# A change to a kernel

A Trainium2 kernel in Tile for eight cores. Each change is traced through the code before it is run; then its result is given, and at the end why.

## The inputs

From the reference program:

~~~python
kernel_name = 'mk_adaln_d1_jaxref_r8_443441'
~~~

The reference program's inputs, by name, type and shape, before any split over the cores:

~~~text
L0_attn_hidden_states: bfloat16 [8, 512, 128]
L0_attn_Wq: bfloat16 [128, 1024]
L0_attn_Wk: bfloat16 [128, 1024]
L0_attn_Wv: bfloat16 [128, 1024]
L0_attn_Wo: bfloat16 [1024, 128]
L0_attn_rel_bias: bfloat16 [32, 16]
L0_ffn_Wg: bfloat16 [8, 128]
L0_ffn_W1: bfloat16 [8, 352, 128]
L0_ffn_W2: bfloat16 [8, 352, 128]
L0_ffn_W3: bfloat16 [8, 128, 352]
L0_c: bfloat16 [8, 128]
L0_wmod: bfloat16 [128, 768]
~~~

## The kernel

This version passes the check below.

~~~python
import ml_dtypes
import numpy as np
from concourse import mybir
import concourse.bass as bass
F = mybir.dt.float32
FR = mybir.dt.float32r
BF = mybir.dt.bfloat16
U32 = mybir.dt.uint32
A = mybir.AluOpType
AF = mybir.ActivationFunctionType
AX = mybir.AxisListType
S, D, H, DK, E, HID = 512, 128, 16, 64, 8, 352
NB, MAXD = 32, 128
SHIFT = 20.0
NEARW = 474
H0 = (0, 128, 224)
GL = 601
RL = 1023
def input_shard_spec():
    ax = ("core_a", "core_b", "hbm")
    return {"L0_attn_hidden_states": (ax, None, None), "L0_c": (ax, None)}
def _bucket(rp):
    rp = np.asarray(rp)
    nb = NB // 2
    ret = (rp > 0).astype(np.int32) * nb
    a = np.abs(rp)
    me = nb // 2
    f = np.maximum(a, 1).astype(np.float32)
    large = me + (np.log(f / np.float32(me)) / np.float32(np.log(MAXD / me)) * np.float32(nb - me)).astype(np.int32)
    large = np.minimum(large, nb - 1)
    return ret + np.where(a < me, a, large)
def _consts():
    n = np.arange(GL)
    oh = np.zeros((NB, GL), np.float32)
    oh[_bucket(383 - n), n] += 1.0
    oh[15] -= 1.0
    dl = np.zeros((NB, 128), np.float32)
    dl[31] += 1.0
    dl[15] -= 1.0
    rel = np.concatenate([oh, dl], 1)
    sel = np.zeros((E, E, 128), np.float32)
    for e in range(E):
        sel[e, e] = 1.0
    return rel, sel.reshape(E, E * 128), np.eye(128, dtype=np.float32)
EBW = {
    0: {0: (0, 218), 1: (0, 256), 2: (0, 256), 3: None},
    1: {0: None, 1: (0, 90), 2: (0, 218), 3: (0, 256)},
}
def kernel(tc, ins, outs):
    nc = tc.nc
    rel_np, sel_np, eye_np = _consts()
    rel_d = nc.inline_tensor(rel_np.astype(ml_dtypes.bfloat16), name="c_rel")
    eye_d = nc.inline_tensor(eye_np, name="c_eye")
    rel2 = np.zeros((NB, RL), np.float32)
    rel2[_bucket(S - 1 - np.arange(RL)), np.arange(RL)] = 1.0
    rel2_d = nc.inline_tensor(rel2, name="c_rel2")
    bex = nc.dram_tensor("bias_rows", [8, 2, 128, RL - 127], F)
    rscr = nc.dram_tensor("r_scratch", [H, RL], F)
    gscr = nc.dram_tensor("g_scratch", [H, GL], F)
    x_in, c_in = ins["L0_attn_hidden_states"], ins["L0_c"]
    PE, ACT, DVE, POOL = (
        mybir.EngineType.PE,
        mybir.EngineType.Activation,
        mybir.EngineType.DVE,
        mybir.EngineType.Pool,
    )
    with tc.sbuf_pool(name="sb", bufs=1) as sb, tc.sbuf_pool(name="wk", bufs=1) as wk, tc.sbuf_pool(
        name="nz", bufs=2
    ) as nz, tc.sbuf_pool(name="fw", bufs=3) as fw, tc.psum_pool(
        name="ps", bufs=1
    ) as ps, tc.sbuf_pool(name="ebp", bufs=3) as ebp, tc.sbuf_pool(name="pp", bufs=5) as pp:
        SP = mybir.EngineType.SP
        EVERY = {PE, ACT, DVE, POOL, SP}
        pro = tc.manual_schedule(engines=EVERY)
        pro.__enter__()
        c_b = sb.tile([128, 1], BF, name="c_b")
        nc.scalar.dma_start(c_b[:], c_in[0:1, :].rearrange("o d -> d o"))
        x_b = sb.tile([128, 4, 128], BF, name="x_b")
        nc.sync.dma_start(x_b[:].rearrange("p (h c) d -> p h c d", h=2), x_in[0].rearrange("(h p c) d -> p h c d", h=2, c=2))
        wmod_b = sb.tile([128, 768], BF, name="wmod_b")
        nc.scalar.dma_start(wmod_b[:], ins["L0_wmod"][:, :])
        nc.scalar.preload_act_table_set("silu_and_others")
        eye = sb.tile([128, 128], F, name="eye")
        nc.sync.dma_start(eye[:], eye_d[:, :])
        relc = sb.tile([NB, GL + 128], BF, name="relc")
        nc.gpsimd.dma_start(relc[:], rel_d[:, :])
        rb_b = sb.tile([NB, H], BF, name="rb_b")
        nc.gpsimd.dma_start(rb_b[:], ins["L0_attn_rel_bias"][:, :])
        wq = sb.tile([128, 1024], BF, name="wq")
        nc.sync.dma_start(wq[:], ins["L0_attn_Wq"][:, :])
        wkk = sb.tile([128, 1024], BF, name="wkk")
        nc.sync.dma_start(wkk[:], ins["L0_attn_Wk"][:, :])
        wv = sb.tile([128, 1024], FR, name="wv")
        nc.gpsimd.dma_start(wv[:], ins["L0_attn_Wv"][:, :])
        warm = sb.tile([128, S], BF, name="warm")
        nc.vector.memset(warm[:], 0.0)
        shiftc = sb.tile([128, 1], F, name="shiftc")
        nc.vector.memset(shiftc[:], -SHIFT)
        epsc = sb.tile([128, 1], F, name="epsc")
        nc.vector.memset(epsc[:], 1e-5)
        nhalf = sb.tile([128, 2], F, name="nhalf")
        nc.vector.memset(nhalf[:], -0.5)
        addc = sb.tile([128, 4], F, name="addc")
        nc.vector.memset(addc[:, 0:4:2], 0.0)
        nc.vector.memset(addc[:, 1:4:2], 1.0)
        vt = sb.tile([128, 4, 8, 3, 64], FR, name="vt")
        nc.gpsimd.memset(vt[:, :, :, 1, :].bitcast(F), 1.0)
        iot = sb.tile([128, 2, E], F, name="iot")
        for e in range(E):
            nc.gpsimd.memset(iot[:, :, e], float(e))
        modv = sb.tile([128, 4], F, name="modv")
        gB = sb.tile([128, 128], F, name="gB")
        gB0 = sb.tile([128, 128], F, name="gB0")
        clow = sb.tile([128, H], F, name="clow")
        ot = sb.tile([128, 8, S], FR, name="ot")
        x2 = sb.tile([128, 4, 128], F, name="x2")
        def gtile(shape, name, dt=F):
            return ps.tile(shape, dt, name=name, tag="g", bufs=3)
        def htile(h, shape, name):
            return ps.tile(shape, F, name=name, tag="m") if h else gtile(shape, name)
        wps = ps.tile([128, S], F, name="wps", tag="m")
        def warmup(n):
            for _ in range(n):
                nc.tensor.matmul(wps[:], warm[:, 0:128], warm[:], start=True, stop=True)
        def filler(n, t=None):
            t = t or ps.tile([128, S], F, name="fil", tag="m")
            for _ in range(n):
                nc.tensor.matmul(t[:], warm[:, 0:128], warm[:], start=True, stop=True)
        sc = wk.tile([128, 1], F, name="sc")
        nc.scalar.activation(sc[:], c_b[:], AF.Silu)
        nc.scalar.preload_act_table_set("natural_log_exp_and_others")
        scp = wk.tile([128, 2], BF, name="scp")
        nc.vector.tensor_copy(scp[:, 0:1], sc[:])
        st = wk.tile([128, 4, 6], F, name="st")
        mv = wk.tile([128, 4, 2], F, name="mv")
        for c in range(4):
            nc.vector.bn_stats(st[:, c, :], x_b[:, c, :])
        nc.vector.tensor_tensor(scp[:, 1:2], sc[:], scp[:, 0:1], op=A.subtract)
        for c in range(4):
            nc.vector.bn_aggr(mv[:, c, :], st[:, c, :])
        rs = wk.tile([128, 4], F, name="rs")
        nc.scalar.activation(rs[:], mv[:, :, 1], AF.Ln, bias=epsc[:, 0:1])
        rstd = wk.tile([128, 4], F, name="rstd")
        nc.scalar.activation(rstd[:], rs[:], AF.Exp, scale=-0.5)
        rb = wk.tile([NB, H], F, name="rb")
        nc.vector.tensor_copy(rb[:], rb_b[:])
        warmup(9)
        gsb = wk.tile([H, GL], F, name="gsb")
        halves = ((0, 301), (301, GL))
        gps = [gtile([H, 301], "gps") for _ in halves]
        mp = gtile([128, 512], "mp")
        for n, i in enumerate((0, 1, 3, 4)):
            for k in range(2):
                nc.tensor.matmul(
                    mp[:, n : n + 1], wmod_b[:, i * 128 : (i + 1) * 128], scp[:, k : k + 1], start=(k == 0), stop=(k == 1)
                )
        for g, (lo, hi) in zip(gps, halves):
            nc.tensor.matmul(g[:, 0 : hi - lo], rb_b[:], relc[:, lo:hi], start=True, stop=True)
            nc.scalar.activation(gsb[:, lo:hi], g[:, 0 : hi - lo], AF.Exp)
        nc.sync.dma_start(gscr[:, :], gsb[:])
        xh = wk.tile([128, 4, 128], F, name="xh", tag="xh")
        h32 = wk.tile([128, S], F, name="h32", tag="h32")
        hh = sb.tile([128, S], BF, name="hh")
        hl = sb.tile([128, S], BF, name="hl")
        hhr = sb.tile([128, S], BF, name="hhr")
        hlr = sb.tile([128, S], BF, name="hlr")
        hr = sb.tile([128, S], FR, name="hr")
        hTs = []
        for c in range(4):
            nc.vector.tensor_scalar(xh[:, c, :], x_b[:, c, :], mv[:, c, 0:1], rstd[:, c : c + 1], op0=A.subtract, op1=A.mult)
            if c == 1:
                nc.vector.tensor_tensor(modv[:], mp[:, 0:4], addc[:], op=A.add)
            if c % 2 == 0:
                hTs.append(gtile([128, 256], "hT"))
            nc.tensor.transpose(hTs[-1][:, c % 2 * 128 : c % 2 * 128 + 128], xh[:, c, :], eye[:])
        for h in range(2):
            cols = slice(h * 256, h * 256 + 256)
            nc.scalar.activation(
                h32[:, cols].rearrange("d (p c) -> d c p", c=2),
                hTs[h][:].rearrange("d (c p) -> d c p", c=2),
                AF.Identity,
                bias=modv[:, 0:1],
                scale=modv[:, 1:2],
            )
            nc.vector.tensor_copy(hh[:, cols], h32[:, cols])
            nc.vector.tensor_tensor(hl[:, cols], h32[:, cols], hh[:, cols], op=A.subtract)
        warmup(4)
        nc.scalar.copy(hhr[:], hh[:, ::-1])
        nc.vector.tensor_copy(hlr[:], hl[:, ::-1])
        nc.gpsimd.tensor_copy(hr[:], h32[:, ::-1])
        vtc = sb.tile([128, 2, 8, 2, 64], FR, name="vtc")
        def low_table():
            mp2 = htile(1, [128, H], "mp2")
            nc.tensor.matmul(mp2[:], relc[:, GL : GL + 128], rb_b[:], start=True, stop=True)
            nc.scalar.activation(clow[:], mp2[:], AF.Exp)
            for a in range(2):
                nc.gpsimd.tensor_copy(
                    vtc[:, a, :, 1 - a, :],
                    clow[:].rearrange("p (i a) -> p a i", a=2)[:, a, :].unsqueeze(2).to_broadcast([128, 8, 64]),
                )
        gaT = sb.tile([128, 1], F, name="gaT")
        scB = wk.tile([128, 2, 128], BF, name="scB", tag="scB")
        def gate_rows():
            for k in range(2):
                nc.gpsimd.tensor_copy(scB[:, k, :], scp[:, k : k + 1].to_broadcast([128, 128]))
        def gate_vectors():
            mp3 = gtile([128, 129], "mp3")
            for k in range(2):
                nc.tensor.matmul(
                    mp3[:, 0:128], scB[:, k, :], wmod_b[:, 5 * 128 : 6 * 128], start=(k == 0), stop=(k == 1), skip_group_check=True
                )
            for k in range(2):
                nc.tensor.matmul(
                    mp3[:, 128:129], wmod_b[:, 2 * 128 : 3 * 128], scp[:, k : k + 1], start=False, stop=(k == 1), skip_group_check=True
                )
            sg2 = wk.tile([128, 129], F, name="sg2")
            nc.vector.tensor_scalar(sg2[:], mp3[:], 0.0, 2.0, op0=A.is_ge, op1=A.mult)
            gn_ = wk.tile([128, 129], F, name="gn_")
            nc.vector.tensor_scalar(gn_[:], mp3[:], -1.0, 0.25, op0=A.mult, op1=A.max)
            nc.vector.tensor_tensor(gn_[:], gn_[:], mp3[:], op=A.max)
            nc.vector.scalar_tensor_tensor(gB[:], sg2[:, 0:128], -1.0, gn_[:, 0:128], op0=A.add, op1=A.mult)
            nc.vector.scalar_tensor_tensor(gaT[:], sg2[:, 128:129], -1.0, gn_[:, 128:129], op0=A.add, op1=A.mult)
        def load_eb(i):
            t = ebp.tile([128, 2, NEARW], F, name="eb")
            g0 = gscr[2 * i : 2 * i + 2, :]
            nc.sync.dma_start(t[:], bass.AP(tensor=g0.tensor, offset=g0.offset, ap=[[1, 128], [GL, 2], [1, NEARW]]))
            return t
        wo_b = sb.tile([128, 8, 128], BF, name="wo_b")
        wg_b = sb.tile([E, 128], BF, name="wg_b")
        w3t = sb.tile([128, 3, E, 128], BF, name="w3t")
        w1t = sb.tile([128, E * HID], BF, name="w1t")
        w2t = sb.tile([128, E * HID], BF, name="w2t")
        wo_r = sb.tile([128, 8, 128], FR, name="wo_r")
        wgf = wk.tile([E, 128], F, name="wgf")
        sel8 = wk.tile([8, 4, 2, 64], FR, name="sel8", tag="h32")
        zr = wk.tile([8, 2, 64], F, name="zr")
        def late_loads(n):
            if n == 2:
                nc.sync.dma_start(wo_b[:], ins["L0_attn_Wo"].rearrange("(c p) d -> p c d", p=128))
                nc.sync.dma_start(wg_b[:], ins["L0_ffn_Wg"][:, :])
            if n == 4:
                for u, h0 in enumerate(H0):
                    nc.sync.dma_start_transpose(
                        w3t[:, u, :, :].rearrange("p e d -> p (e d)"),
                        ins["L0_ffn_W3"].rearrange("e d h -> (e d) h")[:, h0 : h0 + 128],
                    )
            if n == 6:
                nc.sync.dma_start_transpose(w1t[:, 0 : E * HID], ins["L0_ffn_W1"].rearrange("e h d -> (e h) d"))
            if n == 8:
                nc.sync.dma_start_transpose(w2t[:, 0 : E * HID], ins["L0_ffn_W2"].rearrange("e h d -> (e h) d"))
        def late_prep(n):
            if n == 2:
                gate_rows()
            if n == 3:
                nc.gpsimd.tensor_copy(wgf[:], wg_b[:])
                nc.gpsimd.memset(onec[:], 1.0)
            if n == 6:
                nc.gpsimd.tensor_copy(gB0[:], gB[:])
                nc.gpsimd.memset(gB0[0 : H0[1] + 128 - H0[2], :], 0.0)
            if n == 12:
                for a in range(2):
                    nc.gpsimd.tensor_copy(
                        sel8[:, :, a, :], eye[0:8, a * 4 : a * 4 + 4].unsqueeze(2).to_broadcast([8, 4, 64])
                    )
            if n == 8:
                nc.gpsimd.tensor_copy(wo_r[:, 0:4, :], wo_b[:, 0:4, :])
            if n == 9:
                nc.gpsimd.tensor_copy(wo_r[:, 4:8, :], wo_b[:, 4:8, :])
        qk_hi = sb.tile([128, 8, 2, S], BF, name="qk_hi")
        qk_lo = sb.tile([128, 8, 2, S], BF, name="qk_lo")
        NQ = S // 2
        def proj_qk(i):
            for m, (w, hs_) in enumerate(((wq, (hh, hl)), (wkk, (hhr, hlr)))):
                pj = gtile([128, S], "prj") if i else psa.tile([128, S], F, name="prj0", tag="sp", bufs=2)
                for n in range(2):
                    nc.tensor.matmul(pj[:], w[:, i * 128 : (i + 1) * 128], hs_[n][:], start=(n == 0), stop=(n == 1))
                nc.scalar.copy(qk_hi[:, i, m, :], pj[:])
                nc.vector.tensor_tensor(qk_lo[:, i, m, :], pj[:], qk_hi[:, i, m, :], op=A.subtract)
        def proj_v(j, half):
            pj = htile(j == 3 and half == 0, [128, S], "prv")
            rev = slice((3 - j) * 128, (4 - j) * 128)
            nc.tensor.matmul(pj[:], hr[:, rev], wv[:, half * 512 : (half + 1) * 512], start=True, stop=True)
            srcv = pj[:].rearrange("p (h u d) -> p h u d", u=2, d=64)
            dst = vt[:, j, half * 4 : half * 4 + 4, 0:3:2, :]
            if j % 2:
                nc.vector.tensor_copy(dst, srcv)
            else:
                nc.scalar.copy(dst, srcv)
            if j == 3:
                hs_ = slice(half * 4, half * 4 + 4)
                for a in range(2):
                    nc.gpsimd.tensor_tensor(
                        vtc[:, a, hs_, a, :],
                        vt[:, 3, hs_, 2 * a, :].bitcast(F),
                        clow[:].rearrange("p (i a) -> p a i", a=2)[:, a, hs_].unsqueeze(2).to_broadcast([128, 4, 64]),
                        op=A.mult,
                    )
        Ps, pvt, ozt = {}, {}, {}
        later = []
        JU = {0: ((0, 1), (2, 3)), 1: ((1, 2), (3, 0))}
        def scores(s, u):
            h, i = s
            q0 = h * NQ
            sp = psa.tile([128, 2, 2, NQ], F, name="sp", tag="sp", bufs=2)
            P = pp.tile([128, 2, 2, NQ], FR, name="P")
            for g, j in enumerate(JU[h][u]):
                for n, (kk, qq) in enumerate(((qk_hi, qk_hi), (qk_lo, qk_hi), (qk_hi, qk_lo))):
                    for a in range(2):
                        r = slice(a * 64, a * 64 + 64)
                        nc.tensor.matmul(
                            sp[:, a, g, :],
                            kk[r, i, 1, (3 - j) * 128 : (4 - j) * 128],
                            qq[r, i, 0, q0 : q0 + NQ],
                            start=(n == 0 and g == 0),
                            stop=(n == 2),
                            skip_group_check=True,
                        )
            nc.scalar.activation(P[:], sp[:], AF.Exp, bias=shiftc[:, 0:1], scale=0.25)
            for g, j in enumerate(JU[h][u]):
                if EBW[h][j]:
                    w = EBW[h][j][1]
                    m0 = q0 - 128 * j + 256
                    args = (P[:, :, g, 0:w], P[:, :, g, 0:w].bitcast(F), ebs[s][:, :, m0 : m0 + w])
                    if (h, j) in ((0, 1), (1, 3)) or (s, j) == ((1, 7), 2):
                        later.append((u, args))
                    else:
                        nc.gpsimd.tensor_tensor(*args, op=A.mult)
            Ps[s, u] = P
        def late_mults(us=(0, 1)):
            for u, args in later:
                if u in us:
                    nc.vector.tensor_tensor(*args, op=A.mult)
            later[:] = [x for x in later if x[0] not in us]
        def pv(s):
            h, i = s
            t = gtile([128, 2, NQ], "pv") if s == SL[15] else ps.tile([128, 2, NQ], F, name="pv", tag="m")
            for u in range(2):
                P = Ps.pop((s, u))
                for g, j in enumerate(JU[h][u]):
                    for a in range(2):
                        nc.tensor.matmul(
                            t[:, a, :],
                            (vtc[:, a, i, :, :] if (h, j) == (0, 3) else vt[:, j, i, a : a + 2, :]).rearrange("p u d -> p (u d)"),
                            P[:, a, g, :],
                            start=(u == 0 and g == 0 and a == 0),
                            stop=(u == 1 and g == 1),
                            skip_group_check=True,
                        )
            pvt[s] = t
        def slot_no(s):
            return s[0] * 8 + s[1]
        def evac(s):
            t = pvt.pop(s)
            k = slot_no(s)
            if k % 2 == 0:
                ozt[k // 2] = nz.tile([128, 2, 2, NQ], F, name="oz", bufs=2)
            oz = ozt[k // 2]
            if k == 15:
                nc.scalar.copy(oz[:, k % 2], t[:])
            else:
                nc.vector.tensor_copy(oz[:, k % 2], t[:])
            for dst in ("zr", "zc") if k >= 14 else ("zc",):
                for a in range(2):
                    z = 64 - a * 64
                    row = oz[z : z + 1, k % 2, a, :].rearrange("o (x y) -> o x y", x=4)
                    if dst == "zr":
                        nc.sync.dma_start(zr[a * 4 : a * 4 + 4, k - 14, :], row)
                    else:
                        nc.sync.dma_start(zc[k * 8 + a * 4 : k * 8 + a * 4 + 4, :], row)
        zris = []
        def recip(k):
            if not zris:
                zris.append(wk.tile([8, 2, 64], FR, name="zri", tag="scB"))
            zri = zris[0]
            with nc.allow_low_precision(reason="fp32r matmul operand"):
                nc.vector.reciprocal(zri[:, k - 14, :], zr[:, k - 14, :])
        def spread(k):
            rz = ps.tile([128, 4, NQ // 4], F, name="rz", tag="m")
            for x in range(4):
                nc.tensor.matmul(
                    rz[:, x, :],
                    sel8[:, x, :, :].rearrange("p a d -> p (a d)"),
                    zris[0][:, k - 14, :],
                    start=(x == 0),
                    stop=True,
                    skip_group_check=True,
                )
            inv = rz[:].rearrange("p x y -> p (x y)")
            if k == 15:
                norm_scale(k, inv)
            else:
                rs14 = nz.tile([128, 2, NQ], F, name="lnz", bufs=2)
                nc.scalar.copy(rs14[:, 0, :], inv)
                norm_scale(k, rs14[:, 0, :], nc.gpsimd)
        def norm_scale(k, rz, eng=None):
            h, i = SL[k]
            oz = ozt[k // 2]
            for a in range(2):
                r = slice(a * 64, a * 64 + 64)
                (eng or nc.vector).tensor_tensor(
                    ot[r, i, h * NQ : (h + 1) * NQ].rearrange("k (c p) -> k p c", c=2),
                    oz[r, k % 2, a, :].rearrange("k (p c) -> k p c", c=2),
                    rz[r, :].rearrange("k (p c) -> k p c", c=2),
                    op=A.mult,
                )
        lnzs = {}
        def norm_ln(k):
            oz = ozt[k // 2]
            lnz = nz.tile([128, 2, NQ], F, name="lnz", bufs=2)
            for a in range(2):
                o, z = a * 64, 64 - a * 64
                nc.scalar.activation(lnz[o : o + 64, :, :], oz[z : z + 64, :, a, :], AF.Ln)
            lnzs[k] = lnz
        def norm_exp(k):
            nc.scalar.activation(lnzs[k][:], lnzs[k][:], AF.Exp, scale=-1.0)
        def norm_pair_scale(k):
            for j in range(2):
                norm_scale(k + j, lnzs[k][:, j, :])
        zc = sb.tile([128, NQ // 4], F, name="zc")
        okz = sb.tile([128, 1], F, name="okz")
        okb = sb.tile([H, 1], F, name="okb")
        onec = sb.tile([128, 1], F, name="onec")
        flag = sb.tile([1, 1], mybir.dt.int32, name="flag")
        def in_range(ok, src, lo, hi, shape, name, tag):
            g1 = wk.tile(shape, F, name=name, tag=tag)
            nc.vector.tensor_scalar(g1[:], src[:], lo, None, op0=A.is_ge)
            nc.vector.scalar_tensor_tensor(g1[:], src[:], hi, g1[:], op0=A.is_le, op1=A.mult)
            nc.vector.tensor_reduce(ok[:], g1[:], axis=AX.X, op=A.min)
        def bias_check():
            in_range(okb, gsb, float(np.exp(-30.0)), float(np.exp(30.0)), [H, GL], "gbs", "xh")
        def z_check():
            in_range(okz, zc, 2.0**-60, 2.0**60, [128, NQ // 4], "gzs", "gzs")
        def z_count():
            t = htile(1, [1, 1], "cnt")
            nc.tensor.matmul(t[:], okz[:], onec[:], start=True, stop=False)
            nc.tensor.matmul(t[:], okb[:], onec[0:H, :], start=False, stop=True)
            nc.vector.tensor_scalar(flag[:], t[:], 128.0 + H - 0.5, None, op0=A.is_lt)
        aos = {}
        def wo_part(h, lo, hi):
            if lo == 0:
                aos[h] = gtile([128, NQ], "ao")
            ao = aos[h]
            for i in range(lo, hi):
                nc.tensor.matmul(ao[:], wo_r[:, i, :], ot[:, i, h * NQ : (h + 1) * NQ], start=(i == 0), stop=(i == 7))
        def wo_done(h):
            ao = aos[h]
            aoT = nz.tile([128, NQ], F, name="tmp", tag="tmp")
            if h:
                nc.scalar.activation(aoT[:], ao[:], AF.Identity, scale=gaT[:, 0:1])
            else:
                nc.vector.tensor_scalar(aoT[:], ao[:], gaT[:, 0:1], None, op0=A.mult)
            aos[h] = aoT
        def wo_mm(h):
            wo_part(h, 0, 8)
            wo_done(h)
        h2f = sb.tile([128, S], F, name="h2f")
        h2b = sb.tile([128, S], BF, name="h2b")
        wgT = wk.tile([128, E], F, name="wgT")
        def wg_prep():
            t = gtile([128, E], "wgp")
            nc.tensor.transpose(t[:], wgf[:], eye[0:E, 0:E])
            nc.vector.tensor_copy(wgT[:], t[:])
        xh2s, lns = {}, {}
        wts = sb.tile([128, 4, E], F, name="wts")
        def ln2_a(h):
            aoT = aos.pop(h)
            cs = slice(2 * h, 2 * h + 2)
            at = htile(h, [128, 2, 128], "at")
            for c in range(2):
                nc.tensor.transpose(at[:, c, :], aoT[:, c * 128 : (c + 1) * 128], eye[:])
            nc.vector.tensor_tensor(x2[:, cs, :], at[:], x_b[:, cs, :], op=A.add)
            st = nz.tile([128, 2, 6], F, name="st2")
            for c in range(2):
                nc.vector.bn_stats(st[:, c, :], x2[:, 2 * h + c, :])
            lns[h] = st
        def ln2_s(h):
            st = lns[h]
            mv = nz.tile([128, 2, 2], F, name="mv2")
            for c in range(2):
                nc.vector.bn_aggr(mv[:, c, :], st[:, c, :])
            rs = nz.tile([128, 2], F, name="rs2")
            nc.vector.tensor_scalar(rs[:], mv[:, :, 1], 1e-5, None, op0=A.add)
            rstd = nz.tile([128, 2], F, name="rstd2")
            lns[h] = (mv, rs, rstd)
        def ln2_r(h, act=False):
            mv, rs, rstd = lns[h]
            if act:
                nc.scalar.activation(rs[:], rs[:], AF.Ln)
                nc.scalar.activation(rstd[:], rs[:], AF.Exp, scale=-0.5)
            else:
                nc.gpsimd.tensor_tensor(rstd[:], rs[:], nhalf[:], op=A.pow)
        def ln2_x(h):
            mv, rs, rstd = lns.pop(h)
            xh2 = nz.tile([128, 2, 128], F, name="xh2", bufs=1)
            for c in range(2):
                nc.vector.tensor_scalar(
                    xh2[:, c, :], x2[:, 2 * h + c, :], mv[:, c, 0:1], rstd[:, c : c + 1], op0=A.subtract, op1=A.mult
                )
            xh2s[h] = xh2
        def ln2_b(h):
            xh2 = xh2s.pop(h)
            t = htile(h, [128, NQ], "hT2")
            for c in range(2):
                nc.tensor.transpose(t[:, c * 128 : (c + 1) * 128], xh2[:, c, :], eye[:])
            hs_ = slice(h * NQ, (h + 1) * NQ)
            if h:
                nc.scalar.activation(h2f[:, hs_], t[:], AF.Identity, bias=modv[:, 2:3], scale=modv[:, 3:4])
            else:
                nc.vector.tensor_scalar(h2f[:, hs_], t[:], modv[:, 3:4], modv[:, 2:3], op0=A.mult, op1=A.add)
            (nc.gpsimd if h else nc.vector).tensor_copy(h2b[:, hs_], h2f[:, hs_])
        rts, rbs = {}, {}
        def router_a(h):
            t = gtile([128, 2, E], "scp2")
            for c in range(2):
                nc.tensor.matmul(
                    t[:, c, :], h2f[:, h * NQ + c * 128 : h * NQ + (c + 1) * 128], wgT[:], start=True, stop=True
                )
            rts[h] = t
        def router_b(h):
            t = rts.pop(h)
            scs = nz.tile([128, 2, E], F, name="scs")
            nc.vector.tensor_copy(scs[:], t[:])
            m8 = nz.tile([128, 2, 8], F, name="m8")
            i8 = nz.tile([128, 2, 8], U32, name="i8")
            for c in range(2):
                nc.vector.max(m8[:, c, :], scs[:, c, :])
            for c in range(2):
                nc.vector.max_index(i8[:, c, :], m8[:, c, :], scs[:, c, :])
            rbs[h] = (scs, i8)
        def router_c(h):
            scs, i8 = rbs.pop(h)
            idf = nz.tile([128, 2, 2], F, name="idf")
            nc.gpsimd.tensor_copy(idf[:], i8[:, :, 0:2])
            mk0 = nz.tile([128, 2, E], F, name="mk0")
            mk1 = nz.tile([128, 2, E], F, name="mk1")
            nc.vector.tensor_tensor(mk0[:], iot[:], idf[:, :, 0:1].to_broadcast([128, 2, E]), op=A.is_equal)
            nc.vector.tensor_tensor(mk1[:], iot[:], idf[:, :, 1:2].to_broadcast([128, 2, E]), op=A.is_equal)
            mk = nz.tile([128, 2, E], F, name="mk")
            nc.gpsimd.tensor_tensor(mk[:], mk0[:], mk1[:], op=A.add)
            nc.gpsimd.tensor_tensor(wts[:, 2 * h : 2 * h + 2, :], mk[:], scs[:], op=A.mult)
        chunks = [(e, u, h0) for e in range(E) for u, h0 in enumerate(H0)]
        sgs, acts, ys = {}, {}, {}
        def gate(h, k):
            fine = (h, k) == (1, 11)
            gt = pf.tile([128, 2, NQ], F, name="gt", tag="gt", bufs=2)
            for n in range(2):
                e, u, h0 = chunks[2 * k + n]
                col = e * HID + h0
                nc.tensor.matmul(
                    gt[:, n, :], w1t[:, col : col + 128], h2b[:, h * NQ : (h + 1) * NQ], start=True, stop=True, skip_group_check=True
                )
            sg = fw.tile([128, 2, NQ], BF, name="sg")
            for n in range(2) if fine else ():
                nc.scalar.activation(sg[:, n, :], gt[:, n, :], AF.Silu)
            if not fine:
                nc.scalar.activation(sg[:], gt[:], AF.Silu)
            sgs[h, k] = sg
        def upm(h, k):
            ut = pf.tile([128, 2, NQ], F, name="ut", tag="ut", bufs=2)
            for n in range(2):
                e, u, h0 = chunks[2 * k + n]
                col = e * HID + h0
                nc.tensor.matmul(
                    ut[:, n, :], w2t[:, col : col + 128], h2b[:, h * NQ : (h + 1) * NQ], start=True, stop=True, skip_group_check=True
                )
            act = fw.tile([128, 2, NQ], BF, name="act")
            sg = sgs.pop((h, k))
            if (h, k) == (1, 11):
                for n in range(2):
                    nc.vector.tensor_tensor(act[:, n, :], ut[:, n, :], sg[:, n, :], op=A.mult)
            else:
                nc.vector.tensor_tensor(act[:], ut[:], sg[:], op=A.mult)
            acts[h, k] = act
        def ymm(h, k):
            act = acts.pop((h, k))
            for n in range(2):
                e, u, h0 = chunks[2 * k + n]
                if u == 0:
                    ys[h] = gtile([128, 2, 128], "y")
                y = ys[h]
                for c in range(2):
                    nc.tensor.matmul(
                        y[:, c, :],
                        act[:, n, c * 128 : (c + 1) * 128],
                        w3t[:, u, e, :],
                        start=(u == 0 and c == 0),
                        stop=(u == 2),
                        skip_group_check=True,
                    )
                if u == 2:
                    combine(h, e, y)
        def combine(h, e, y):
            wt = wts[:, 2 * h : 2 * h + 2, :]
            xs = x2[:, 2 * h : 2 * h + 2, :]
            if e >= E - 2 or (h == 1 and e == 3):
                for c in range(2):
                    nc.vector.scalar_tensor_tensor(
                        mine[:, h, c, :] if e == E - 1 else xs[:, c, :],
                        y[:, c, :],
                        wt[:, c, e : e + 1],
                        xs[:, c, :],
                        op0=A.mult,
                        op1=A.add,
                    )
            else:
                yw = fw.tile([128, 2, 128], F, name="yw")
                for c in range(2):
                    nc.scalar.activation(yw[:, c, :], y[:, c, :], AF.Identity, scale=wt[:, c, e : e + 1])
                nc.gpsimd.tensor_tensor(xs, xs, yw[:], op=A.add)
        def w3_group(u):
            w = w3t[:, u, :, :]
            g = gB0 if u == 2 else gB
            nc.vector.tensor_tensor(w, w, g[:].unsqueeze(1).to_broadcast([128, E, 128]), op=A.mult)
        def slow_attention():
            rt = pp.tile([128, 2, 2, NQ], FR, name="P")
            oh2 = rt[0:NB, :, :, :].rearrange("p a b c -> p (a b c)").bitcast(F)[:, 0:RL]
            nc.sync.dma_start(oh2, rel2_d[:, :])
            gt2 = pp.tile([128, 2, 2, NQ], FR, name="P")
            tb = gt2[0:H, :, :, :].rearrange("p a b c -> p (a b c)").bitcast(F)[:, 0:RL]
            for lo, hi in ((0, 512), (512, RL)):
                t = gtile([H, 512], "rtab")
                nc.tensor.matmul(t[:, 0 : hi - lo], rb[:], oh2[:, lo:hi], start=True, stop=True)
                nc.vector.tensor_copy(tb[:, lo:hi], t[:, 0 : hi - lo])
            nc.sync.dma_start(rscr[:, :], tb)
            r0 = rscr[0:1, :]
            nc.sync.dma_start(
                bex.rearrange("i a p n -> p (i a) n"),
                bass.AP(tensor=r0.tensor, offset=r0.offset, ap=[[1, 128], [RL, H], [1, RL - 127]]),
            )
            with tc.For_i(0, 8, 1) as i:
                vs_t = pp.tile([128, 4, 1, 3, 64], FR, name="P")
                nc.vector.tensor_copy(vs_t[:], vt[:, :, bass.ds(i, 1), :, :].bitcast(F))
                qs_t = pp.tile([128, 2, 1, 2, S], BF, name="P")
                nc.vector.tensor_copy(qs_t[:, 0], qk_hi[:, bass.ds(i, 1), :, :])
                nc.vector.tensor_copy(qs_t[:, 1], qk_lo[:, bass.ds(i, 1), :, :])
                for a in range(2):
                    for c in range(4):
                        slow_block(i, a, c, vs_t, qs_t)
        def slow_block(i, a, c, vs_t, qs_t):
            r = slice(a * 64, a * 64 + 64)
            bt = pp.tile([128, 2, 2, NQ], FR, name="P")
            bias = bt[:, 0, :, :].rearrange("p a b -> p (a b)").bitcast(F)
            sc_t = bt[:, 1, :, :].rearrange("p a b -> p (a b)").bitcast(F)
            pt_t = pp.tile([128, 2, 2, NQ], FR, name="P")
            pT = pt_t[:, 0, :, :].rearrange("p a b -> p (a b)")
            d = bass.ds(i, 1)
            nc.sync.dma_start(bias, bex[d, a, :, 128 * c : 128 * c + S].rearrange("o p n -> (o p) n"))
            t = gtile([128, S], "ssc")
            for n, (kk, qq) in enumerate(((0, 0), (1, 0), (0, 1))):
                nc.tensor.matmul(
                    t[:],
                    qs_t[r, qq, 0, 0, c * 128 : (c + 1) * 128],
                    qs_t[r, kk, 0, 1, :],
                    start=(n == 0),
                    stop=(n == 2),
                )
            nc.vector.scalar_tensor_tensor(sc_t, t[:], 0.25, bias, op0=A.mult, op1=A.add)
            mx = nz.tile([128, 4], F, name="smx")
            nc.vector.tensor_reduce(mx[:, 0:1], sc_t, axis=AX.X, op=A.max)
            nc.vector.tensor_scalar(mx[:, 1:2], mx[:, 0:1], -1.0, None, op0=A.mult)
            nc.scalar.activation(bias, sc_t, AF.Exp, bias=mx[:, 1:2])
            nc.vector.tensor_reduce(mx[:, 2:3], bias, axis=AX.X, op=A.add)
            nc.vector.reciprocal(mx[:, 3:4], mx[:, 2:3])
            nc.vector.tensor_scalar(bias, bias, mx[:, 3:4], None, op0=A.mult)
            tt = gtile([128, 4, 128], "spt")
            for n in range(4):
                nc.tensor.transpose(tt[:, n, :], bias[:, n * 128 : (n + 1) * 128], eye[:])
            nc.vector.tensor_copy(pT, tt[:].rearrange("p a b -> p (a b)"))
            o = gtile([128, 128], "spo")
            for n in range(4):
                nc.tensor.matmul(
                    o[:],
                    vs_t[:, 3 - n, 0, a : a + 2, :].rearrange("p u d -> p (u d)"),
                    pT[:, n * 128 : (n + 1) * 128],
                    start=(n == 0),
                    stop=(n == 3),
                )
            h, lo = c // 2, (c % 2) * 64
            nc.vector.tensor_copy(
                ot[r, d, h * NQ : (h + 1) * NQ].rearrange("k o (c p) -> k (o p) c", c=2)[:, lo : lo + 64, :],
                o[r, :].rearrange("k (p c) -> k p c", c=2),
            )
        mine = sb.tile([128, 2, 2, 128], BF, name="mine")
        def ffn_step(h, k):
            if k + 2 < 12:
                gate(h, k + 2)
                upm(h, k + 2)
            elif (h, k) == (0, 10):
                gate(1, 0)
                upm(1, 0)
            ymm(h, k)
        def slow_ffn():
            with tc.For_i(0, E, 1) as e:
                y = gtile([128, 2, 128], "sy")
                for u, h0 in enumerate(H0):
                    t = pf.tile([128, 2, NQ], F, name="sgt", tag="gt", bufs=2)
                    for n, w in enumerate((w1t, w2t)):
                        nc.tensor.matmul(
                            t[:, n, :],
                            w[:, bass.ds(e * HID + h0, 128)],
                            h2b[:, 0:NQ],
                            start=True,
                            stop=True,
                            skip_group_check=True,
                        )
                    sg = pp.tile([128, 2, NQ], BF, name="P")
                    nc.scalar.activation(sg[:, 0, :], t[:, 0, :], AF.Silu)
                    act = pp.tile([128, 2, NQ], BF, name="P")
                    nc.vector.tensor_tensor(act[:, 0, :], t[:, 1, :], sg[:, 0, :], op=A.mult)
                    for c in range(2):
                        nc.tensor.matmul(
                            y[:, c, :],
                            act[:, 0, c * 128 : (c + 1) * 128],
                            w3t[:, u, bass.ds(e, 1), :].rearrange("p o n -> p (o n)"),
                            start=(u == 0 and c == 0),
                            stop=(u == 2),
                            skip_group_check=True,
                        )
                for c in range(2):
                    nc.vector.scalar_tensor_tensor(
                        x2[:, c, :], y[:, c, :], wts[:, c, bass.ds(e, 1)], x2[:, c, :], op0=A.mult, op1=A.add
                    )
            nc.vector.tensor_copy(mine[:, 0, :, :], x2[:, 0:2, :])
            for k in range(1):
                sg = pp.tile([128, 2, NQ], BF, name="P")
                for n, w in enumerate((w1t, w2t)):
                    t = pf.tile([128, 2, NQ], F, name="sgt", tag="gt", bufs=2)
                    for j in range(2):
                        e, u, h0 = chunks[2 * k + j]
                        nc.tensor.matmul(
                            t[:, j, :], w[:, e * HID + h0 : e * HID + h0 + 128], h2b[:, NQ:], start=True, stop=True, skip_group_check=True
                        )
                    if n == 0:
                        nc.scalar.activation(sg[:], t[:], AF.Silu)
                    else:
                        nc.vector.tensor_tensor(acts[1, k][:], t[:], sg[:], op=A.mult)
        every = [sb.tile([128, 8, 256], BF, name=f"every{h}") for h in range(2)]
        def exchange(h, parts):
            w = 128 // parts
            rows = [slice(i * w, (i + 1) * w) for i in range(parts)]
            with tc.collective(
                replica_groups=[list(range(8))], shared_outs=[every[h][r] for r in rows], sems=parts
            ) as cc:
                for r, recv in zip(rows, cc.sems):
                    cc.remote_dma_broadcast_einops(
                        every[h][r],
                        mine[r, h, :, :].rearrange("p c d -> p (c d)"),
                        remote_sem=recv,
                        repeat="R p f -> S p R f",
                    )
                for n, (r, recv) in enumerate(zip(rows, cc.sems)):
                    cc.wait_inc(recv, 16, acquire=[every[h][r]])
                    (nc.scalar if n % 2 else nc.sync).dma_start(
                        outs[0][:, h * NQ + 2 * r.start : h * NQ + 2 * r.stop, :].rearrange(
                            "r (p c) d -> p r (c d)", c=2
                        ),
                        every[h][r],
                    )
        pro.__exit__(None, None, None)
        SL = [(h, i) for h in range(2) for i in range(8)]
        psa_cm = tc.psum_pool(name="psa", bufs=1)
        psa = psa_cm.__enter__()
        ebs = {}
        dums = wk.tile([128, 1], F, name="dums")
        with tc.manual_schedule(engines={PE, ACT, POOL, SP}):
            ebs[0, 0] = load_eb(0)
            ebs[0, 1] = load_eb(1)
            proj_qk(0)
            low_table()
            for j in range(4):
                proj_v(j, 0)
            proj_qk(1)
            dve = tc.manual_schedule(engines={DVE})
            dve.__enter__()
            for n in range(16):
                s = SL[n]
                if n + 2 < 16:
                    ebs[SL[n + 2]] = load_eb(SL[n + 2][1])
                late_loads(n)
                if n == 15:
                    norm_ln(12)
                    norm_exp(12)
                scores(s, 0)
                scores(s, 1)
                if n == 15:
                    nc.scalar.activation(dums[:], shiftc[:], AF.Silu)
                if n < 6:
                    proj_qk(n + 2)
                if 1 <= n < 5:
                    proj_v(n - 1, 1)
                if n >= 1:
                    pv(SL[n - 1])
                    if n == 15:
                        router_a(0)
                        filler(6, gtile([128, S], "fil"))
                    evac(SL[n - 1])
                    if n == 15:
                        late_mults((0,))
                        router_b(0)
                        late_mults()
                        router_c(0)
                late_prep(n)
                late_mults()
                if n == 14:
                    ln2_b(0)
                if 3 <= n < 14 and n % 2:
                    norm_ln(n - 3)
                if 4 <= n < 15 and n % 2 == 0:
                    norm_exp(n - 4)
                    norm_pair_scale(n - 4)
                if n == 2:
                    bias_check()
                if n == 5:
                    gate_vectors()
                if n in (7, 10, 11):
                    w3_group((7, 10, 11).index(n))
                if n == 9:
                    wg_prep()
                if n == 11:
                    wo_mm(0)
                if n == 12:
                    ln2_a(0)
                    ln2_s(0)
                if n == 13:
                    ln2_r(0, True)
                    ln2_x(0)
            psa_cm.__exit__(None, None, None)
            pf_cm = tc.psum_pool(name="pf", bufs=1)
            pf = pf_cm.__enter__()
            for m in range(2):
                gate(0, m)
            pv(SL[15])
            for m in range(2):
                upm(0, m)
            recip(14)
            evac(SL[15])
            for j in range(2):
                norm_scale(12 + j, lnzs[12][:, j, :], nc.gpsimd)
            for k in range(12):
                if k == 2:
                    recip(15)
                ffn_step(0, k)
                if k == 0:
                    wo_part(1, 0, 4)
                if k == 1:
                    spread(14)
                if k == 2:
                    wo_part(1, 4, 6)
                    spread(15)
                if k == 4:
                    wo_part(1, 6, 8)
                    wo_done(1)
                if k == 5:
                    ln2_a(1)
                    ln2_s(1)
                    ln2_r(1)
                if k == 6:
                    filler(1)
                    ln2_x(1)
                if k == 7:
                    filler(1)
                    ln2_b(1)
                if k == 8:
                    z_check()
                if k == 10:
                    z_count()
            filler(4, gtile([128, S], "fil"))
            unsafe = nc.values_load(flag[0:1, 0:1], min_val=0, max_val=1)
            dve.__exit__(None, None, None)
            with tc.If(unsafe > 0):
                slow_attention()
                for h in range(2):
                    wo_mm(h)
                    ln2_a(h)
                    ln2_s(h)
                    ln2_r(h)
                    ln2_x(h)
                    ln2_b(h)
                router_a(0)
                router_b(0)
                router_c(0)
                nc.scalar.preload_act_table_set("silu_and_others")
                slow_ffn()
            exchange(0, 1)
            with tc.manual_schedule(engines={DVE}):
                gate(1, 1)
                router_a(1)
                router_b(1)
                upm(1, 1)
                router_c(1)
                for k in range(12):
                    ffn_step(1, k)
            exchange(1, 4)
        pf_cm.__exit__(None, None, None)
~~~

## The check

Each version is built for the chip and then run in the instruction-level simulator with its race detector on. The run must end, and the outputs must be finite and agree with the reference within bounds. A version can fail by a data race, a semaphore race, a deadlock, NaN or inf, wrong values, a read of memory that it has not written, or a refusal by the build. The simulator fills memory that was never written with NaN and refuses most reads of bytes that still belong to an earlier tile. Tile gives a tile its slot at its first write; tiles of one tag take their slots in the order in which the code first writes them, while other ready work may be reordered; a deadlock over slots is found when the kernel is built.

## Change 1, to the kernel above

~~~diff
--- before.py
+++ after.py
@@ -91,7 +91,6 @@
         wkk = sb.tile([128, 1024], BF, name="wkk")
         nc.sync.dma_start(wkk[:], ins["L0_attn_Wk"][:, :])
         wv = sb.tile([128, 1024], FR, name="wv")
-        nc.gpsimd.dma_start(wv[:], ins["L0_attn_Wv"][:, :])
         warm = sb.tile([128, S], BF, name="warm")
         nc.vector.memset(warm[:], 0.0)
         shiftc = sb.tile([128, 1], F, name="shiftc")
@@ -104,10 +103,7 @@
         nc.vector.memset(addc[:, 0:4:2], 0.0)
         nc.vector.memset(addc[:, 1:4:2], 1.0)
         vt = sb.tile([128, 4, 8, 3, 64], FR, name="vt")
-        nc.gpsimd.memset(vt[:, :, :, 1, :].bitcast(F), 1.0)
         iot = sb.tile([128, 2, E], F, name="iot")
-        for e in range(E):
-            nc.gpsimd.memset(iot[:, :, e], float(e))
         modv = sb.tile([128, 4], F, name="modv")
         gB = sb.tile([128, 128], F, name="gB")
         gB0 = sb.tile([128, 128], F, name="gB0")
@@ -133,60 +129,79 @@
         nc.vector.tensor_copy(scp[:, 0:1], sc[:])
         st = wk.tile([128, 4, 6], F, name="st")
         mv = wk.tile([128, 4, 2], F, name="mv")
-        for c in range(4):
-            nc.vector.bn_stats(st[:, c, :], x_b[:, c, :])
-        nc.vector.tensor_tensor(scp[:, 1:2], sc[:], scp[:, 0:1], op=A.subtract)
-        for c in range(4):
-            nc.vector.bn_aggr(mv[:, c, :], st[:, c, :])
-        rs = wk.tile([128, 4], F, name="rs")
-        nc.scalar.activation(rs[:], mv[:, :, 1], AF.Ln, bias=epsc[:, 0:1])
         rstd = wk.tile([128, 4], F, name="rstd")
-        nc.scalar.activation(rstd[:], rs[:], AF.Exp, scale=-0.5)
+        xh = wk.tile([128, 4, 128], F, name="xh", tag="xh")
+        def norm1(h, lo=False):
+            for c in (2 * h, 2 * h + 1):
+                nc.vector.bn_stats(st[:, c, :], x_b[:, c, :])
+            if lo:
+                nc.vector.tensor_tensor(scp[:, 1:2], sc[:], scp[:, 0:1], op=A.subtract)
+            for c in (2 * h, 2 * h + 1):
+                nc.vector.bn_aggr(mv[:, c, :], st[:, c, :])
+            cs = slice(2 * h, 2 * h + 2)
+            nc.gpsimd.tensor_scalar(rstd[:, cs], mv[:, cs, 1], 1e-5, None, op0=A.add)
+            nc.gpsimd.tensor_tensor(rstd[:, cs], rstd[:, cs], nhalf[:], op=A.pow)
+        def apply1(h):
+            for c in (2 * h, 2 * h + 1):
+                nc.vector.tensor_scalar(
+                    xh[:, c, :], x_b[:, c, :], mv[:, c, 0:1], rstd[:, c : c + 1], op0=A.subtract, op1=A.mult
+                )
         rb = wk.tile([NB, H], F, name="rb")
-        nc.vector.tensor_copy(rb[:], rb_b[:])
         warmup(9)
         gsb = wk.tile([H, GL], F, name="gsb")
         halves = ((0, 301), (301, GL))
-        gps = [gtile([H, 301], "gps") for _ in halves]
         mp = gtile([128, 512], "mp")
-        for n, i in enumerate((0, 1, 3, 4)):
-            for k in range(2):
-                nc.tensor.matmul(
-                    mp[:, n : n + 1], wmod_b[:, i * 128 : (i + 1) * 128], scp[:, k : k + 1], start=(k == 0), stop=(k == 1)
-                )
-        for g, (lo, hi) in zip(gps, halves):
-            nc.tensor.matmul(g[:, 0 : hi - lo], rb_b[:], relc[:, lo:hi], start=True, stop=True)
-            nc.scalar.activation(gsb[:, lo:hi], g[:, 0 : hi - lo], AF.Exp)
-        nc.sync.dma_start(gscr[:, :], gsb[:])
-        xh = wk.tile([128, 4, 128], F, name="xh", tag="xh")
         h32 = wk.tile([128, S], F, name="h32", tag="h32")
         hh = sb.tile([128, S], BF, name="hh")
         hl = sb.tile([128, S], BF, name="hl")
         hhr = sb.tile([128, S], BF, name="hhr")
         hlr = sb.tile([128, S], BF, name="hlr")
         hr = sb.tile([128, S], FR, name="hr")
-        hTs = []
-        for c in range(4):
-            nc.vector.tensor_scalar(xh[:, c, :], x_b[:, c, :], mv[:, c, 0:1], rstd[:, c : c + 1], op0=A.subtract, op1=A.mult)
-            if c == 1:
+        norm1(0, True)
+        apply1(0)
+        for n, i in enumerate((0, 1, 3, 4)):
+            for k in range(2):
+                nc.tensor.matmul(
+                    mp[:, n : n + 1], wmod_b[:, i * 128 : (i + 1) * 128], scp[:, k : k + 1], start=(k == 0), stop=(k == 1)
+                )
+        for h in range(2):
+            if h:
+                norm1(1)
                 nc.vector.tensor_tensor(modv[:], mp[:, 0:4], addc[:], op=A.add)
-            if c % 2 == 0:
-                hTs.append(gtile([128, 256], "hT"))
-            nc.tensor.transpose(hTs[-1][:, c % 2 * 128 : c % 2 * 128 + 128], xh[:, c, :], eye[:])
-        for h in range(2):
+                apply1(1)
+            hT = gtile([128, 256], "hT")
+            for c in range(2):
+                nc.tensor.transpose(hT[:, c * 128 : c * 128 + 128], xh[:, 2 * h + c, :], eye[:])
+            if h == 0:
+                lo, hi = halves[0]
+                g = gtile([H, 301], "gps")
+            else:
+                lo, hi = halves[1]
+                g = wps[0:H, 0:301]
+            nc.tensor.matmul(g[:, 0 : hi - lo], rb_b[:], relc[:, lo:hi], start=True, stop=True)
+            nc.scalar.activation(gsb[:, lo:hi], g[:, 0 : hi - lo], AF.Exp)
             cols = slice(h * 256, h * 256 + 256)
             nc.scalar.activation(
                 h32[:, cols].rearrange("d (p c) -> d c p", c=2),
-                hTs[h][:].rearrange("d (c p) -> d c p", c=2),
+                hT[:].rearrange("d (c p) -> d c p", c=2),
                 AF.Identity,
                 bias=modv[:, 0:1],
                 scale=modv[:, 1:2],
             )
+        nc.sync.dma_start(gscr[:, :], gsb[:])
+        nc.gpsimd.memset(vt[:, :, :, 1, :].bitcast(F), 1.0)
+        for e in range(E):
+            nc.gpsimd.memset(iot[:, :, e], float(e))
+        for n in range(2):
+            nc.gpsimd.dma_start(wv[:, n * 512 : n * 512 + 512], ins["L0_attn_Wv"][:, n * 512 : n * 512 + 512])
+        for h in range(2):
+            cols = slice(h * 256, h * 256 + 256)
             nc.vector.tensor_copy(hh[:, cols], h32[:, cols])
             nc.vector.tensor_tensor(hl[:, cols], h32[:, cols], hh[:, cols], op=A.subtract)
         warmup(4)
         nc.scalar.copy(hhr[:], hh[:, ::-1])
         nc.vector.tensor_copy(hlr[:], hl[:, ::-1])
+        nc.vector.tensor_copy(rb[:], rb_b[:])
         nc.gpsimd.tensor_copy(hr[:], h32[:, ::-1])
         vtc = sb.tile([128, 2, 8, 2, 64], FR, name="vtc")
         def low_table():
~~~

### Trace

1. The hunks, in order.
   - Hunk 1 removes the `wv` load on the Pool queue.
   - Hunk 2 removes the `vt` ones memset and the `iot` memsets.
   - Hunk 3 covers the rest:
     - `rs` with its Ln and Exp goes. `norm1(h, lo)` takes its place, with two Pool instructions writing `rstd`; `apply1(h)` writes `xh`.
     - The `rb` copy moves down.
     - The `gps` list of two "g" tiles becomes one "g" tile plus a view of `wps` (tag "m").
     - The modulation matmuls into `mp` now follow `norm1(0, True)` and `apply1(0)`.
     - One loop over `h` now holds the transposes, the bias-table matmul, its Exp and the `h32` Identity activation. The add that writes `modv` sits under `if h:`.
     - The `gscr` store, the `vt` and `iot` memsets, and the `wv` load in two halves of 512 columns come after that loop.

2. Moved initialisations: do `wv`, `vt` and `iot` still get their bytes before a read? `wv` is read first in `proj_v`, inside the later schedule. Its halves cover columns 0:512 and 512:1024, so all 1024 columns. The load converts BF16 or F32 input to FR on the Pool queue as before; the Trainium skill's DMA page allows casts there. `vt[:, :, :, 1, :]` is read in `pv`, and `iot` in `router_c`, both later. `rb` is read only in `slow_attention`. Each closes by program order, with the tracked dependency.

3. Statistics. `norm1(0, True)` runs `bn_stats` for c = 0 and 1, then writes `scp[:, 1:2]`, then `bn_aggr` for c = 0 and 1. Pool then computes `rstd[:, 0:2] = mv[:, 0:2, 1] + 1e-5` and raises it to `nhalf`. `nhalf` is [128, 2] and holds -0.5, written by the earlier `nc.vector.memset(nhalf[:], -0.5)`. Shapes are [128, 2] on all three operands. All are SBUF, so the ban on GpSimd access to PSUM is not touched. The same pow form on Pool stands in `ln2_r`. `norm1(1)` covers c = 2 and 3 and columns 2:4. The in-place `rstd` pair is a Pool read after a Pool write in the same partitions, and Tile supplies the dependency. This closes.

4. `apply1(0)` writes `xh` for c = 0 and 1 from `mv` and `rstd` columns 0 and 1, all written by then. The matmuls into `mp` read both columns of `scp`; column 0 comes from the earlier copy and column 1 from `norm1(0, True)`. Eight matmuls, n = 0..3 with k = 0 and 1, fill `mp[:, 0:4]`. Each group finishes before the next starts, so a later clear of the written-bits does not break an open sum.

5. PSUM slots of tag "g", with three buffers. First writes run in the order `mp`, `hT` for h = 0, `gps`, then `hT` for h = 1. The fourth needs one of these three slots back. The last reader of `mp` is the `modv` add, which the code places before the h = 1 transposes, and that add waits only on `mp`'s matmuls and earlier DVE work. Could this form a cycle? DVE at h = 1 runs `norm1(1)`, the add and `apply1(1)`; none needs the h = 1 `hT`. No cycle appears from the slots.

6. The `wps` view. `g = wps[0:H, 0:301]` is [16, 301], and halves[1] is 301 to 601, 300 columns, so the write fits one bank. It follows `warmup(9)` on TensorE and uses start=True. The Exp reads it, and `warmup(4)` overwrites `wps` afterwards with a tracked write-after-read. `gsb` gets columns 0:301 and 301:601, all 601, before the `gscr` store. This closes too.

7. The loop by hand, h = 0. `if h:` is false, so no `norm1(1)`, no `modv` add and no `apply1(1)` is issued. `hT` is written by two transposes of `xh[:, 0, :]` and `xh[:, 1, :]`. The gps matmul and its Exp follow. Then the Identity activation into `h32[:, 0:256]` is issued with `bias=modv[:, 0:1]` and `scale=modv[:, 1:2]`. Who writes `modv` before this?

8. Writers of `modv`. Its tile is made with `modv = sb.tile([128, 4], F, name="modv")`, with no memset. The sole writer in the whole changed kernel is `nc.vector.tensor_tensor(modv[:], mp[:, 0:4], addc[:], op=A.add)`, and it stands under `if h:`. Its first execution is at h = 1, after the h = 0 activation in code order. In the old code the add ran at c == 1 of an earlier loop, before either activation. So the first trip reads eight bytes per partition that nothing has written.

9. Could the scheduler still place the add first? Dependencies follow the order in which instructions are traced. The activation comes first and the add second, so the edge between them is read-before-write: the add waits for the activation. Reordering other ready work cannot reverse that edge, and the region is also a manual schedule over every engine. No earlier tile can supply valid data either: `sb` has bufs=1 and `modv` has its own tag, so its bytes are fresh. The h = 0 read meets unwritten SBUF on every schedule.

10. Consequence. At h = 0 the activation computes scale times input plus bias with two unwritten operands; the Trainium skill's ScalarE page states both are applied per partition before the function. With NaN fill, `h32[:, 0:256]` would turn to NaN and pass into `hh`, `hl` and `hr`. The h = 1 trip is well formed: the add precedes that activation, and columns 256:512 would be right.

11. Remaining places. `hh` and `hl` copies come after both `h32` halves, then the reversed copies read them. `epsc` loses its only reader and is harmless. `xh` keeps its tag "xh" with the later `gbs` reuse unchanged.

12. Weighing. The slot, view, Pool and moved-load questions close. One fault stands: the h = 0 activation takes bias and scale from `modv` before its only write, certain on every schedule. NaN spreading into the results would be its later effect, and a refusal when a tile without a first write is read is a less likely form. The forecast is a read of memory never written.

Verdict before the run: it reads memory that it has not written, or goes out of bounds (chance of passing: 3 in 100).

### Result

The version read memory that it had not written, or went out of bounds.

~~~text
concourse.bass_interp.WorkerFailure: Worker process crashed during simulation: 1 (exit code 1), 2 (exit code 1), 3 (exit code 1), 4 (exit code 1), 5 (exit code 1), 6 (exit code 1), 7 (exit code 1), 8 (exit code 1)
Worker 1 raised RuntimeError: Attempt to read data for sbuf tensor modv_148 (id: 22) accessed memory that's uninitialized
(The other workers' errors are in this exception's `raised`, and on stderr.)
~~~

## Trying a fix

Step 8 found this fault. Worker 1's message names `modv_148`, the tile `modv` whose only write stands under `if h:`, behind the h = 0 Identity activation. The add must run before the loop; its operands `mp` and `addc` are complete there.

~~~diff
--- before.py
+++ after.py
@@ -165,8 +165,8 @@
                     mp[:, n : n + 1], wmod_b[:, i * 128 : (i + 1) * 128], scp[:, k : k + 1], start=(k == 0), stop=(k == 1)
                 )
+        nc.vector.tensor_tensor(modv[:], mp[:, 0:4], addc[:], op=A.add)
         for h in range(2):
             if h:
                 norm1(1)
-                nc.vector.tensor_tensor(modv[:], mp[:, 0:4], addc[:], op=A.add)
                 apply1(1)
             hT = gtile([128, 256], "hT")
~~~

The add now precedes both activations, so each reads written `bias` and `scale`. VectorE waits there only for the `mp` matmuls, whose `scp` columns it wrote earlier, so no cycle forms. The fourth "g" tile still gets a slot after this add. No space is added. What remains is a fault hidden so far, in the split statistics, the Pool power or the `wps` view; steps 3, 5 and 6 find none. Chance of passing: 88 in 100.

The patched version passed the check.

The pass confirms that writing `modv` before both activations clears the refusal, and it exposed no second fault; the patched version was not run on a chip. The patch cures the fault and keeps the rest of the change. It gives up an overlap: `norm1(1)` now stands behind an add that waits for the `mp` matmuls. The try is too strict where it says that the add must run before the loop: it could also stand directly before the activation, run at h = 0 only. That leaves the order on VectorE the same, so it does not give the overlap back.

## Why change 1 failed

For most reads, an activation's bias and scale included, a tile's bytes must be written before their first read, and the dependency follows the order in which the code issues the two. The first half of the rule comes from the check, the second from how Tile tracks accesses. Before the change, the add at c == 1 of the earlier loop protected both activations. A chip would be harmed (not run): the ScalarE page gives `out = func(scale * in + bias)`, so half of `h32` would be built from whatever SBUF held.

The trace in hindsight. The forecast was right. Steps 7 to 9 decided it.

Step 5 is false where it says that the add "waits only on `mp`'s matmuls and earlier DVE work": in the failing version it also waits for the h = 0 activation, which reads `modv` before it, as step 9 says. Its finding of no cycle stands, since neither that activation nor the work in front of it on ScalarE and TensorE needs the h = 1 `hT`.

The result settles step 12's remaining doubt: the simulator stops at the read itself, before any NaN spreads. The patched version passes with the moved loads, the `wps` view and the Pool power in place, so together they cause no failure in the check; no run tested one of them alone.

To carry over. When a tile's write stands under a condition on the loop index, run the first trip by hand and find who wrote each operand, bias and scale included, before it is read.
